# A change to a kernel

A Trainium2 kernel in raw Bass. Each change is traced through the code before it is run; then its result is given, and at the end why.

## The inputs

From the reference program:

~~~python
kernel_name = 'mk_audio_tower_d2_tok_audfeat512_r4_ba1c73'
~~~

The reference program's inputs, by name, type and shape:

~~~text
x: float32 [32, 750, 64]
L0_tok_W: float32 [1024, 128]
L0_tok_b: float32 [128]
L0_tok_gamma: float32 [128]
L0_tok_beta: float32 [128]
L0_attn_A_log: float32 [128, 16]
L0_attn_ln_gamma: float32 [128]
L0_attn_ln_beta: float32 [128]
L0_attn_delta_W: float32 [128, 1]
L0_attn_delta_b: float32 [1]
L0_attn_B_W: float32 [128, 2048]
L0_attn_B_b: float32 [2048]
L0_attn_C_W: float32 [128, 2048]
L0_attn_C_b: float32 [2048]
L0_attn_D_W: float32 [128, 128]
L0_attn_D_b: float32 [128]
L0_attn_D_scale: float32 [128]
L0_attn_key_W: float32 [128, 64]
L0_attn_key_b: float32 [64]
L0_attn_recall_W: float32 [64, 128]
L0_attn_recall_b: float32 [128]
L0_attn_gate_W: float32 [128, 1]
L0_attn_gate_b: float32 [1]
L0_attn_M: float32 [64, 64]
L0_ffn_w_gating: float32 [128, 6]
L0_ffn_gamma: float32 [128]
L0_ffn_w1: float32 [6, 128, 512]
L0_ffn_w2: float32 [6, 512, 128]
L1_attn_qkv_w: float32 [384, 128]
L1_attn_qkv_b: float32 [384]
L1_attn_rpb: float32 [16, 13]
L1_attn_proj_w: float32 [128, 128]
L1_attn_proj_b: float32 [128]
L1_ffn_router_w: float32 [11, 128]
L1_ffn_W1: float32 [6, 128, 341]
L1_ffn_b1: float32 [6, 341]
L1_ffn_W2: float32 [6, 341, 128]
L1_ffn_b2: float32 [6, 128]
~~~

## The kernel

This version passes the check below. Parts that the changes do not touch are left out, as marked.

~~~python
import math
from contextlib import ExitStack
import concourse.bass as bass
from concourse import mybir
def audio_tower(nc, t, out):
    f32 = mybir.dt.float32
    f32r = mybir.dt.float32r
    ALU = mybir.AluOpType
    ACT = mybir.ActivationFunctionType
    AX = mybir.AxisListType.X
    B, L, D = out.shape
    CB = 4
    NCH = B // CB
    NP = NCH // 2
    CT = CB * L
    TOK = B * L
    G = L + 1
    NS = 16
    NE = 6
    HID = 512
    HT = HID // D
    FF = 341
    FT = 3
    FR = FF - 2 * D
    K = 7
    HEADS = 16
    OH = K * HEADS
    NPART = 11
# ... lines 29 to 33 left out
    SCALE = float(D // HEADS) ** -0.5
# ... lines 35 to 45 left out
    with ctx:
        def sb(name, shape, dt=f32):
            return ctx.enter_context(nc.sbuf_tensor("s_" + name, shape, dt))
        def sem(name):
            return ctx.enter_context(nc.semaphore(name))
# ... lines 51 to 83 left out
        psum = ctx.enter_context(nc.psum_tensor("psum", [128, 8, 512], f32))
# ... lines 85 to 93 left out
        def take(*shape, parts=128):
            n = 1
            for s in shape:
                n *= s
            view = R[0:parts, taken[0]:taken[0] + n]
            taken[0] += n
            assert taken[0] <= R_COLS
            if len(shape) > 1:
                ax = "abcd"[:len(shape)]
                view = view.rearrange("p (" + " ".join(ax) + ") -> p " + " ".join(ax),
                                      **{x: s for x, s in zip(ax, shape)})
            return view
        def bank(b, parts=128, n=CT):
            return psum[0:parts, b, 0:n]
        def bank_tm(b):
            return psum[0:L, b, 0:CB * D].rearrange("p (j d) -> p j d", j=CB)
# ... lines 110 to 122 left out
        class Tally:
# ... lines 124 to 128 left out
            def wait(self, apart=False):
                (wait_apart(self.eng, self.sem, self.base + self.n) if apart
                 else self.eng.wait_ge(self.sem, self.base + self.n))
            def loop(self, trips, per):
                start = self.base + self.n
                with self.eng.Fori(0, trips) as i:
                    self.base, self.n = start + i * per, 0
                    yield i
# ... lines 137 to 141 left out
        def fm(tile, c):
            return tile[:, bass.ds(c * CT, CT)]
# ... lines 144 to 156 left out
        def norm_stats(dve, nm, step, src, u, two=False):
# ... lines 158 to 200 left out
        def norm_transposes(pe, nm, u, c, banks):
            for w in range(nm.n):
# ... lines 203 to 208 left out
                for j in range(CB):
                    ins = pe.transpose(psum[:, b, j * L:(j + 1) * L], (xs1 if w else xs)[:, u, j, :], ident[0:L, 0:L])
                ins.then_inc(nm.xT_ready, 1)
        def norm_copies(act, nm, u, c, banks, scale=None, bias=None, dst=xfm, hi=None):
            for w in range(nm.n):
                wait_apart(act, nm.xT_ready, 2 * nm.n + nm.n * c + w + 1)
                b = banks[w if nm.n == 2 else u]
                if w == 0:
                    if nm.n == 1 and hi is not None:
                        act.activation(fm(hi, c), bank(b), ACT.Copy)
                    ins = act.activation(dst[:, u] if dst is lgx else fm(dst, c), bank(b), ACT.Copy)
                else:
                    act.activation(fm(hi, c), bank(b), ACT.Identity, scale=scale, bias=bias)
                    ins = act.activation(fm(xnfm, c), bank(b), ACT.Identity, scale=scale, bias=bias)
# ... lines 223 to 226 left out
        y_fm = take(2, CT)
# ... lines 228 to 250 left out
        split_hi = sb("split_hi", [128, NE * FF], f32r)
        split_lo = sb("split_lo", [128, NE * FF], f32r)
# ... lines 253 to 272 left out
        sig = take(2, CT)
        cF = take(2, CT)
        lgx = take(2, CT)
# ... lines 276 to 298 left out
        before = take(L, parts=L)
# ... lines 300 to 318 left out
        rt_const, token_ready, ones_ready = sem("rt_const"), sem("token_ready"), sem("ones_ready")
        cnt_mm, cum_ready, cnt_read = sem("cnt_mm"), sem("cum_ready"), sem("cnt_read")
        tile_ready, slot_ready, id_ready = sem("tile_ready"), sem("slot_ready"), sem("id_ready")
        w1 = take(NE, HID)
        w2 = take(NE, HT, D)
        XN = take(B, XD, parts=L)
        xt = take(2, XD)
        xeT = take(2, TS)
        ot = take(2, D)
        w12_ready = sem("w12_ready")
        scat_done = sem("scat_done")
        xt_ready = [sem("xt_ready0"), sem("xt_ready1")]
        xT_mm = sem("xT_mm")
        xeT_ready = sem("xeT_ready")
        h_mm = sem("h_mm")
        hid_ready = sem("hid_ready")
        hT_mm = sem("hT_mm")
        hidT_ready = sem("hidT_ready")
        o_mm = sem("o_mm")
        ot_ready = sem("ot_ready")
        ot_stored = [sem("ot_stored0"), sem("ot_stored1")]
        og_ready = [sem("og_ready0"), sem("og_ready1")]
        d_end = taken[0]
        fresh()
        hid = take(2, HID)
        hidT = take(2, HT, TS)
# ... lines 345 to 356 stand in the diff
        v1 = take(NE, FF)
        v2 = take(NE, 2, D)
        v2b = take(NE, D, parts=FR)
        b1b = take(NE, parts=FR)
        b2T = take(NE)
        pwT = take(NE, NPART, parts=CB)
        diag = take(NE, CB, parts=CB)
        ones4 = take(D, parts=CB)
        assert d_end <= W_AT and taken[0] == W_AT + W_COLS
        fresh()
        qkv = take(2, 3, CT)
        prod = take(K, CT)
        S_fm = take(CT, parts=OH)
        P_tm = take(2, CB, OH, parts=L)
        P_fm = take(2, CT, parts=OH)
        pv = take(2, CT)
        pv_t = take(2, CT)
        mx = take(2, CB, HEADS, parts=L)
        sm = take(2, CB, HEADS, parts=L)
        qb = take(1)
        nE = Norm("e", 1)
        wE_ready, qb_ready = sem("wE_ready"), sem("qb_ready")
        qkv_mm, qkv_ready = sem("qkv_mm"), sem("qkv_ready")
        prod_r, S_mm, S_ready = sem("at_prod"), sem("S_mm"), sem("S_ready")
        ST_ready, sub_done, exp_done, P_ready = sem("ST_ready"), sem("sub_done"), sem("exp_done"), sem("P_ready")
        PT_ready, P_fm_ready = sem("PT_ready"), sem("P_fm_ready")
        pb_mm, pb_free = sem("pb_mm"), sem("pb_free")
        proj_mm = sem("proj_mm")
        fh = take(3, FT, CT)
        facc = take(CT)
        ftmp = take(2, CT)
# ... lines 388 to 391 left out
        euler = take(NPART, parts=CB)
        bias_added = sem("bias_added")
        ewp = take(NE, NPART, parts=CB)
# ... lines 395 to 420 left out
        def _(sp):
# ... lines 422 to 432 left out
            sp.dma_start(smallw[:, 0:NE + NPART], t["smallw"]).then_inc(wload, 16)
# ... lines 434 to 456 left out
            for dst, name in ((w_qkv, "w_qkv"), (w_proj, "w_proj"), (sel, "sel"), (spread, "spread"),
                              (rpb_w, "rpb_w"), (posc, "posc")):
# ... lines 459 to 473 left out
            for c in range(NCH):
                if c >= 2:
                    sp.wait_ge(og_ready[c % 2], 16 * (c // 2))
                sp.dma_start(seqs(OG, c), y_rows[c * CT:(c + 1) * CT].rearrange("(b l) d -> l b d", l=L))\
# ... lines 478 to 486 left out
        def _(pool):
# ... lines 488 to 555 left out
                pool.indirect_dma_start(y_rows, bass.IndirectOffsetOnAxis(ap=ids[:, n:n + 1], axis=0),
                                        ot[:, n % 2], None).then_inc(ot_stored[n % 2], 16)
            for u in range(2):
                pool.wait_ge(ot_stored[u], 16 * (NTILE // 2))
            stage_end(pool, 4)
            def rstd_e(c, u):
                wait_apart(pool, nE.var_ready, c + 1)
                norm_pool(pool, nE, step, u, c, nE.rstd_ready, False)
            def add_experts(f, lo, hi, first_wait=None):
                for layer, e, j in FFN[lo:hi]:
                    if (layer, j) == (2, FT - 1):
                        if e == 0 and first_wait is not None:
                            wait_apart(pool, fT_ready, first_wait)
                        wait_apart(pool, fo_free, f * NE + e + 3)
                        if e:
                            wait_apart(pool, facc_add, f * NE + e + 2)
                        a3, t3 = (x.rearrange("p (j l) -> p j l", j=CB) for x in (facc, ftmp[:, e % 2]))
                        other = bb.rearrange("p (j o) -> p j o", o=1).to_broadcast([D, CB, L]) if e == 0 else a3
                        pool.tensor_tensor(a3, t3, other, ALU.add).then_inc(facc_add, 1)
            step.add(pool.memset(euler, math.e))
            step.wait(True)
            def pool_chunk(c, u, att=True, ffn=True, out=True, nxt=True):
                f = c - 1
                if ffn:
                    pool.wait_ge(rt_max, f + 1)
                    pool.tensor_tensor(z[:, 1, 0:NPART], euler, z[:, 0, 0:NPART], ALU.pow).then_inc(rt_exp, 1)
                if att:
# ... lines 583 to 590 stand in the diff
                    for o in range(1, K):
                        wait_apart(pool, pb_free, c * K + o + 1)
# ... lines 593 to 598 stand in the diff
                    norm_pool(pool, nF, step, u, c, nF.rstd_ready, False)
                if ffn:
                    add_experts(f, 27 if att else 17, NF)
            rstd_e(0, 0)
            pool_chunk(0, 0, ffn=False, out=False)
            pool_chunk(1, 1, out=False)
            for c in range(2, NCH - 1):
                pool_chunk(c, c % 2)
            pool_chunk(NCH - 1, 1, nxt=False)
            pool_chunk(NCH, 0, att=False)
            stage_end(pool, 5)
        @block.scalar
        def _(act):
            act.wait_ge(cols_ready, 16)
            act.activation(A_pos[:, :], cols[:, at["A_log"]:at["A_log"] + NS], ACT.Exp).then_inc(prep_act, 1)
            act.sem_inc(y_fm_ready, 2)
            act.sem_inc(nA.xT_free, 2)
            def load_table(func, k):
                act.activation(unused[:, k:k + 1], ident[:, 0:1], func)
            def bias_copy(i):
                for u in range(2):
                    act.wait_ge(y_mm, i * 2 + u + 3)
                    act.wait_ge(yT_ready, i * 2 + u + 1)
                    act.activation(y_fm[:, u], bank(u), ACT.Identity, bias=col("tok_b"), scale=1.0)\
                        .then_inc(y_fm_ready, 1)
            def norms_fm(i):
# ... lines 625 to 659 left out
            def group(tile, u, h):
                return tile[:, u, h * HB * CT:(h + 1) * HB * CT].rearrange("p (s n) -> p s n", s=HB)
# ... lines 662 to 664 left out
            def silus(i, first=False):
                for u in range(2):
                    n = i * 2 + u
                    act.wait_ge(B_free, n + 1)
                    for h in range(NH):
                        wait_apart(act, bc_mm, n * 2 * NH + h + 1)
                        act.activation(group(bufB, u, h), psum[:, h * HB:(h + 1) * HB, 0:CT], ACT.Silu,
# ... lines 672 to 675 left out
                    for h in range(NH):
                        wait_apart(act, bc_mm, n * 2 * NH + NH + h + 1)
                        act.activation(group(bufC, u, h), psum[:, h * HB:(h + 1) * HB, 0:CT], ACT.Silu,
# ... lines 679 to 692 left out
            def gates(i):
                for u in range(2):
                    act.wait_ge(hm_mm, i * 2 + u + 1)
                    act.wait_ge(hm_free, i * 2 + u + 1)
                    act.activation(sig[:, u], bank(2 + u), ACT.Sigmoid, bias=col("gate_b"), scale=1.0)\
# ... lines 698 to 718 left out
            def gelu(t, u):
                act.wait_ge(hT_mm, t + 1)
                act.wait_ge(h_mm, t + 3)
                act.activation(hid[:, u], psum[:, 2 + u, 0:HID], ACT.Gelu).then_inc(hid_ready, 1)
            def rows_out(t, u, stored=None):
# ... lines 724 to 726 left out
                act.activation(ot[:, u], psum[:, 6 + u, 0:D], ACT.Copy).then_inc(ot_ready, 1)
# ... lines 728 to 740 left out
            act.mul(qb, col("qkv_b"), SCALE).then_inc(qb_ready, 1)
            act.wait_ge(qb_ready, 1)
            norm_copies(act, nE, 0, 0, (7, 7))
            act.sem_inc(nF.xT_free, 2)
            act.sem_inc(f_free, 2)
            def gelus(f, lo, hi):
                for layer, e, j in FFN[lo:hi]:
                    if layer == 1:
                        kk = D if j < 2 else FR
                        if j == 0:
                            act.wait_ge(fo_mm, f * NE + e + 1)
                        wait_apart(act, f_mm, (f * NE + e) * FT + j + 1)
                        act.activation(fh[0:kk, e % 3, j], bank(j % 2 if e % 2 == 0 else (j + 1) % 2, kk), ACT.Gelu,
                                       bias=col("b1", 2 * e + j) if j < 2 else b1b[:, e:e + 1], scale=1.0)\
                            .then_inc(f_free, 1)
            def act_chunk(c, u, att=True, ffn=True, nxt=True):
                f = c - 1
                if att:
                    for k, b in enumerate((6, 7, 3)):
                        act.wait_ge(qkv_mm, c * 3 + k + 1)
                        act.activation(qkv[:, u, k], bank(b), ACT.Identity,
                                       bias=qb if k == 0 else col("qkv_b", k),
                                       scale=SCALE if k == 0 else 1.0).then_inc(qkv_ready, 1)
                if ffn:
                    gelus(f, 0, 9)
                else:
                    act.wait_ge(wF_ready, 8 * 16)
                    act.activation(v1_hi[:, :, :], v1, ACT.Copy).then_inc(v1_hi_ready, 1)
                if att:
                    act.wait_ge(S_mm, c + 1)
                    act.activation(S_fm, bank(3, OH), ACT.Copy).then_inc(S_ready, 1)
                    load_table(ACT.Exp, 0)
                    act.wait_ge(sub_done, c + 1)
                    act.activation(P_tm[:, u], P_tm[:, u], ACT.Exp).then_inc(exp_done, 1)
                    if ffn:
                        load_table(ACT.Gelu, 1)
                if ffn:
                    gelus(f, 9, 17)
                if att:
                    act.wait_ge(PT_ready, c + 1)
                    act.activation(P_fm[:, u], bank(3, OH), ACT.Copy).then_inc(P_fm_ready, 1)
                if ffn:
                    gelus(f, 17, NF)
                if att and nxt:
                    norm_copies(act, nE, 1 - u, c + 1, (7, 7))
                if att:
                    norm_copies(act, nF, u, c, (5, 5), dst=xnfm, hi=xn_hi)
            act_chunk(0, 0, ffn=False)
            act_chunk(1, 1)
            for c in range(2, NCH - 1):
                act_chunk(c, c % 2)
            act_chunk(NCH - 1, 1, nxt=False)
            act_chunk(NCH, 0, att=False)
            stage_end(act, 5)
        @block.vector
        def _(dve):
            step = Tally(dve, dve_step)
            dve.wait_ge(wload, N_PREP)
            dve.wait_ge(cols_ready, 16)
            step.add(dve.tensor_tensor(w_D[:, :], wprep[:, 0, :], rows[:, 3, :], ALU.mult))
# ... lines 801 to 814 left out
            dve.tensor_copy(MR[:, :], psum[0:64, 7, 0:D]).then_inc(prep_cp, 1)
            dve.wait_ge(prep_mm, 2)
            step.add(dve.tensor_copy(w_mem[:, :], psum[:, 7, 0:D]))
            dve.tensor_tensor(mem_b[:, :], psum[:, 7, D:D + 1], col("recall_b"), ALU.add).then_inc(prep_read, 1)
# ... lines 819 to 849 left out
            def delta_arg(i):
                for u in range(2):
                    c = i * 2 + u
                    dve.wait_ge(delta_mm, c + 1)
                    dve.tensor_scalar(dl[:, bass.ds(c * CT + 1, CT)], bank(6 + u), col("delta_b"), 0.0, ALU.add, ALU.min)\
# ... lines 855 to 938 left out
            for h in range(NH):
                dve.wait_ge(skip_mm, h + 1)
                y3 = Y[:, h * HB * CT:(h + 1) * HB * CT].rearrange("p (s n) -> p s n", s=HB)
                dve.scalar_tensor_tensor(y3, psum[:, h * HB:(h + 1) * HB, 0:CT], skip_b[:, 0:1], y3, ALU.add, ALU.add)
# ... lines 943 to 946 left out
            def memory_read(i):
                for u in range(2):
# ... lines 949 to 951 left out
                    step.add(dve.scalar_tensor_tensor(cF[:, u], bank(u), mem_b[:, 0:1], sig[:, u], ALU.add, ALU.mult))
# ... lines 953 to 975 left out
            def choose(i):
# ... lines 977 to 980 left out
                step.add(dve.tensor_copy(lg8.rearrange("p (u j) e -> p u (j e)", u=2),
                                         psum[0:L, 6:8, LG0:LG0 + CB * NE]))
# ... lines 983 to 994 left out
            def place(i):
# ... lines 996 to 998 left out
                dve.tensor_tensor(rank, cum8, by_expert(psum[0:L, 0, LG0:LG0 + NE]), ALU.add).then_inc(cnt_read, 1)
# ... lines 1000 to 1035 left out
            tt(over, psum[0:1, 0, LG0:LG0 + NE].rearrange("p (e o) -> p e o", o=1).to_broadcast([1, NE, NTHR]),
# ... lines 1037 to 1065 left out
            tt(r3, r3, r1, ALU.add)
            step.add(dve.tensor_scalar(r3, r3, 1e-9, None, ALU.add))
            step.wait()
            step.add(dve.reciprocal(r3, r3))
            step.wait()
            tt(gate[:, :], r1, r3, ALU.mult)
            stage_end(dve, 3)
            dve.sem_inc(id_ready, 2)
            def tile_in(t, u):
                dve.wait_ge(xT_mm, t + 3)
                dve.tensor_copy(ids[:, bass.ds(t, 1)], xt[:, u, D:D + 1]).then_inc(id_ready, 1)
                dve.wait_ge(h_mm, t + 1)
                dve.tensor_scalar(xeT[:, u], psum[:, u, 0:TS], col("ffn_gamma"), None, ALU.mult).then_inc(xeT_ready, 1)
            def hidden_copy(t, u):
                dve.wait_ge(o_mm, t + 1)
                dve.wait_ge(hT_mm, t + 3)
                dve.tensor_copy(hidT[:, u].rearrange("p j t -> p (j t)"), psum[:, 4 + u, 0:HID]).then_inc(hidT_ready, 1)
            tile_in(0, 0)
            tile_in(1, 1)
            with dve.Fori(1, NTILE // 2) as i:
                for u in range(2):
                    tile_in(i * 2 + u, u)
                    hidden_copy(i * 2 + u - 2, u)
            hidden_copy(NTILE - 2, 0)
            hidden_copy(NTILE - 1, 1)
            stage_end(dve, 4)
            def first_experts(c, u):
# ... lines 1093 to 1101 stand in the diff
                norm_apply(dve, nE, u, c)
            dve.sem_inc(fo_free, 2)
            dve.sem_inc(facc_add, 2)
            for u in range(2):
                dve.sem_inc(out_done[u], 16)
            E0, E1 = K // 2, L - K // 2
            def per_head(x):
                return x.rearrange("p j (h o) -> p j h o", o=1).to_broadcast([L, CB, HEADS, K])
            def windowed(u, o, other, k, op_out):
                q3 = other.rearrange("p (j l) -> p j l", j=CB)
                k3 = qkv[:, u, k].rearrange("p (j l) -> p j l", j=CB)
                o3 = op_out.rearrange("p (j l) -> p j l", j=CB)
                yield o3[:, :, E0:E1], q3[:, :, E0:E1], k3[:, :, o:o + E1 - E0]
                for lo, at_k in ((0, o), (E1, L - K + o)):
                    yield (o3[:, :, lo:lo + E0], q3[:, :, lo:lo + E0],
                           k3[:, :, at_k:at_k + 1].to_broadcast([128, CB, E0]))
            N = slice(0, NPART)
            zz = [z[:, k, N] for k in range(8)]
            s1 = [zs[:, k:k + 1] for k in range(8)]
            def ts(o, a, x, y, p, q=None):
                if q is None:
                    step.add(dve.tensor_scalar(o, a, x, None, p))
                else:
                    step.add(dve.tensor_scalar(o, a, x, y, p, q))
                step.wait()
            def red(o, a, op):
# ... lines 1128 to 1135 left out
            def weigh_experts(f, lo, hi):
                for layer, e, j in FFN[lo:hi]:
                    if (layer, j) == (2, FT - 1):
# ... lines 1139 to 1141 left out
                        dve.tensor_tensor(ftmp[:, e % 2].rearrange("p (j l) -> p j l", j=CB),
                                          bank((2, 4)[e % 2]).rearrange("p (j l) -> p j l", j=CB), w, ALU.mult)\
                            .then_inc(fo_free, 1)
            def store_chunk(g, u, turn):
                dve.wait_ge(fT_ready, g + 1)
                dve.wait_ge(out_done[u], 16 * (turn + 1))
                dve.tensor_tensor(fo[:, u], bank_tm(6), seqs(H, g), ALU.add).then_inc(out_ready, 1)
            def dve_chunk(c, u, turn, att=True, ffn=True, out=True, nxt=True):
                f = c - 1
                if ffn:
                    dve.wait_ge(lgt_mm, f + 1)
                    ts(zz[0], psum[0:CB, 5, 448:448 + NPART], 1.0 / L, None, ALU.mult)
                    red(s1[0], zz[0], ALU.max)
                    dve.tensor_scalar(zz[0], zz[0], s1[0], None, ALU.subtract).then_inc(rt_max, 1)
                if att:
                    dve.wait_ge(qkv_ready, c * 3 + 3)
                    q3, k3 = (qkv[:, u, k].rearrange("p (j l) -> p j l", j=CB) for k in (0, 1))
                    p4 = prod.rearrange("p o (j l) -> p o j l", j=CB)
                    for lo, w0 in ((0, 0), (E1, L - K)):
                        dve.tensor_tensor(
                            p4[:, :, :, lo:lo + E0],
                            q3[:, :, lo:lo + E0].rearrange("p (o j) l -> p o j l", o=1).to_broadcast([D, K, CB, E0]),
                            k3[:, :, w0:w0 + K].rearrange("p j (o l) -> p o j l", l=1).to_broadcast([D, K, CB, E0]),
                            ALU.mult)
                    for o in range(K):
                        dve.tensor_tensor(p4[:, o, :, E0:E1], q3[:, :, E0:E1], k3[:, :, o:o + E1 - E0], ALU.mult)\
                            .then_inc(prod_r, 1)
                if not ffn:
                    dve.wait_ge(v1_hi_ready, 1)
                    dve.tensor_tensor(v1_lo[:, :, :], v1, v1_hi[:, :, :].bitcast(f32), ALU.subtract).then_inc(v1_split, 1)
                if ffn:
                    dve.wait_ge(rt_exp, f + 1)
                    red(s1[1], zz[1], ALU.add)
                    step.add(dve.reciprocal(s1[1], s1[1]))
                    step.wait()
                    ts(zz[1], zz[1], s1[1], None, ALU.mult)
                    first_largest(zz[1], s1[2], zz[2])
                    step.add(dve.scalar_tensor_tensor(zz[3], zz[2], -2.0, zz[1], ALU.mult, ALU.add))
                    step.wait()
                    first_largest(zz[3], s1[3], zz[4])
                    step.add(dve.tensor_tensor(zz[2], zz[2], zz[4], ALU.add))
                    tt(s1[4], s1[2], s1[3], ALU.add)
                    step.add(dve.reciprocal(s1[4], s1[4]))
                    step.wait()
                    step.add(dve.scalar_tensor_tensor(zz[5], zz[2], s1[4], zz[1], ALU.mult, ALU.mult))
                    step.wait()
                    if f == 0:
                        dve.wait_ge(wF_ready, 8 * 16)
                    tt(ewp, pwT, zz[5].rearrange("p (o k) -> p o k", o=1).to_broadcast([CB, NE, NPART]), ALU.mult)
                    red(ewr, ewp, ALU.add)
                    step.add(dve.scalar_tensor_tensor(ewr, ewr, 1e-6, ewr, ALU.is_gt, ALU.mult))
# ... lines 1193 to 1202 stand in the diff
                    dve.wait_ge(ST_ready, c + 1)
# ... lines 1204 to 1209 stand in the diff
                    step.wait()
                    step.add(dve.reciprocal(sm[:, u], sm[:, u]))
                    step.wait()
                    dve.tensor_tensor(p4, p4, per_head(sm[:, u]), ALU.mult).then_inc(P_ready, 1)
                if ffn:
                    dve.wait_ge(ew_mm, f + 1)
                    step.add(dve.tensor_copy(ew, psum[:, 5, 464:464 + NE * CB].rearrange("p (e b) -> p e b", e=NE)))
                    step.wait()
                    step.add(dve.tensor_tensor(ewb, ew, b2T.rearrange("p (e o) -> p e o", o=1).to_broadcast([D, NE, CB]),
                                               ALU.mult))
                    step.wait()
                    dve.tensor_reduce(bb, ewb.rearrange("p e b -> p b e"), AX, ALU.add).then_inc(ew_ready, 1)
# ... lines 1222 to 1227 stand in the diff
                            dve.wait_ge(pv_add, c * (K - 1) + o - 2)
                        dst_t = pv[:, u] if o == 0 else pv_t[:, o % 2]
                        for dst, a, b in windowed(u, o, bank(6 + o % 2), 2, dst_t):
                            ins = dve.tensor_tensor(dst, a, b, ALU.mult)
# ... lines 1232 to 1237 stand in the diff
                    dve.wait_ge(bias_added, c + 1)
                    step.add(dve.tensor_tensor(seqs(H, c), bank_tm(3), seqs(H, c), ALU.add))
                    step.wait(True)
                    norm_stats(dve, nF, step, seqs(H, c), u)
                    if nxt:
                        normed_e(c + 1, 1 - u)
                    dve.wait_ge(nF.rstd_ready, c + 1)
                    norm_apply(dve, nF, u, c)
                if ffn:
                    weigh_experts(f, 27 if att else 17, NF)
                if att:
                    dve.wait_ge(nF.xT_free, c + 3)
                    dve.tensor_tensor(fm(xn_lo, c), fm(xnfm, c), fm(xn_hi, c).bitcast(f32), ALU.subtract)\
# ... lines 1251 to 1257 stand in the diff
            for c in range(2, NCH - 1):
                dve_chunk(c, c % 2, c // 2)
            dve_chunk(NCH - 1, 1, NP - 1, nxt=False)
            dve_chunk(NCH, 0, NP, att=False)
            store_chunk(NCH - 1, 1, NP - 1)
            stage_end(dve, 5)
        @block.tensor
        def _(pe):
            pe.sem_inc(y_mm, 2)
            pe.sem_inc(yT_ready, 2)
            pe.sem_inc(nA.xT_ready, 4)
            pe.sem_inc(yT_free, 2)
            def embed(i):
                for u in range(2):
                    c = i * 2 + u
                    pe.wait_ge(xg_ready[u], 16 * (i + 1))
                    pe.wait_ge(y_fm_ready, c + 1)
                    x4 = xg[:, u].rearrange("p j (b g) -> p j b g", b=CB)
                    for n in range(8):
                        j, h = n // 2, n % 2
                        ins = pe.matmul(bank(u).rearrange("p (b l) -> p b l", b=CB), w_emb[:, j, h, :],
                                        x4[:, j, :, h:h + L], start=(n == 0), stop=(n == 7))
                    ins.then_inc(y_mm, 1)
            def to_tm(i):
                for u in range(2):
                    c = i * 2 + u
# ... lines 1284 to 1291 left out
            def delta(i):
                for u in range(2):
# ... lines 1294 to 1296 left out
                    pe.matmul(bank(6 + u), wprep[:, 1, :], fm(xnfm, c), start=True, stop=True).then_inc(delta_mm, 1)
# ... lines 1298 to 1302 left out
            pe.matmul(psum[0:64, 7, 0:D], wprep[0:64, 4, 0:64], wprep[0:64, 5, :], start=True, stop=True)\
                .then_inc(prep_mm, 1)
            pe.wait_ge(prep_cp, 1)
            pe.matmul(psum[:, 7, 0:D], wprep[0:64, 3, :], MR[:, :], start=True, stop=True)
            pe.matmul(psum[:, 7, D:D + 1], MR[:, :], keyb[:, :], start=True, stop=True).then_inc(prep_mm, 1)
# ... lines 1308 to 1320 left out
            def states(i, s):
                for u in range(2):
# ... lines 1323 to 1325 left out
                    for k in range(2):
                        for h in range(NH):
                            pe.wait_ge(bc_free, n * 2 * NH + k * NH + h + 1)
                            for c in range(h * HB, (h + 1) * HB):
                                a, b = c * CT, (c + 1) * CT
                                pe.matmul(bank(c), w_hi[:, s, u, k, :], xn_lo[:, a:b], start=True, stop=False)
                                pe.matmul(bank(c), w_lo[:, s, u, k, :], xn_hi[:, a:b], start=False, stop=False)
                                ins = pe.matmul(bank(c), w_hi[:, s, u, k, :], xn_hi[:, a:b], start=False, stop=True)
# ... lines 1334 to 1338 left out
            for c in range(NCH):
                pe.matmul(bank(c), w_D[:, :], xfm[:, c * CT:(c + 1) * CT], start=True, stop=False)
            for u in range(2):
                pe.wait_ge(prod_ready, NS - 1 + u)
                for c in range(NCH):
                    ins = pe.matmul(bank(c), ident[:, :], bufC[:, u, c * CT:(c + 1) * CT], start=False, stop=(u == 1))
# ... lines 1345 to 1349 left out
            def read_memory(i):
                for u in range(2):
                    c = i * 2 + u
                    pe.wait_ge(hm_free, c + 1)
                    pe.matmul(bank(u), w_mem[:, :], fm(Y, c), start=True, stop=True)
                    pe.matmul(bank(2 + u), wprep[:, 2, :], fm(Y, c), start=True, stop=True).then_inc(hm_mm, 1)
# ... lines 1356 to 1363 left out
            def logits(i):
                for u in range(2):
# ... lines 1366 to 1368 left out
                    for j in range(CB):
                        ins = pe.matmul(psum[0:L, 6 + u, LG0 + j * NE:LG0 + (j + 1) * NE],
# ... lines 1371 to 1376 left out
            def counts(i, total=False):
                n = psum[0:L, 0, LG0:LG0 + NE]
# ... lines 1379 to 1405 left out
            def tile_in(t, u):
                pe.wait_ge(xt_ready[u], 8 * (t - u) + 16)
                pe.transpose(psum[:, u, 0:TS], xt[:, u, 0:D], ident[:, :]).then_inc(xT_mm, 1)
# ... lines 1409 to 1416 left out
            def layer1(t, u, e):
                pe.wait_ge(xeT_ready, t + 1)
                pe.wait_ge(hid_ready, t + 1)
                pe.matmul(psum[:, 2 + u, 0:HID], xeT[:, u], w1[:, bass.ds(e, 1), :].rearrange("p a h -> p (a h)"),
                          start=True, stop=True).then_inc(h_mm, 1)
            def turn(t, u):
                pe.wait_ge(hid_ready, t + 3)
                for j in range(HT):
                    ins = pe.transpose(psum[:, 4 + u, j * TS:(j + 1) * TS], hid[:, u, j * D:(j + 1) * D], ident[:, :])
                ins.then_inc(hT_mm, 1)
            def layer2(t, u, e):
                pe.wait_ge(hidT_ready, t + 1)
                pe.wait_ge(ot_ready, t + 1)
                for j in range(HT):
                    ins = pe.matmul(psum[:, 6 + u, 0:D], hidT[:, u, j], w2[:, bass.ds(e, 1), j].rearrange("p a d -> p (a d)"),
# ... lines 1432 to 1436 left out
            def moe_step(t, u, more=True):
# ... lines 1438 to 1441 left out
                turn(t - 1, 1 - u)
# ... lines 1443 to 1451 left out
            turn(0, 0)
# ... lines 1453 to 1457 left out
            turn(NTILE - 1, 1)
# ... lines 1459 to 1466 left out
            def ffn(f, lo, hi):
                for layer, e, j in FFN[lo:hi]:
                    kk = D if j < 2 else FR
                    if layer == 1:
                        if (e, j) == (0, 0):
                            pe.wait_ge(xf_split, f + 1)
                        pe.wait_ge(f_free, (f * NE + e) * FT + j + 1)
                        o = bank(j % 2 if e % 2 == 0 else (j + 1) % 2, kk)
                        w_hi_, w_lo_ = v1_hi[:, e, j * D:j * D + kk], v1_lo[:, e, j * D:j * D + kk]
                        pe.matmul(o, w_hi_, fm(xn_lo, f), start=True, stop=False)
                        pe.matmul(o, w_lo_, fm(xn_hi, f), start=False, stop=False)
                        pe.matmul(o, w_hi_, fm(xn_hi, f), start=False, stop=True).then_inc(f_mm, 1)
                    else:
                        if j == 0:
                            pe.wait_ge(fo_free, f * NE + e + 1)
                            pe.wait_ge(f_free, 2 + (f * NE + e) * FT + FT)
                        w = v2[:, e, j, :] if j < 2 else v2b[:, e, :]
                        ins = pe.matmul(bank((2, 4)[e % 2]), w, fh[0:kk, e % 3, j], start=(j == 0), stop=(j == FT - 1))
                        if j == FT - 1:
                            ins.then_inc(fo_mm, 1)
            def result_tm(g):
                pe.wait_ge(facc_add, g * NE + NE + 2)
                for j in range(CB):
                    ins = pe.transpose(bank_tm(6)[:, j, :], facc[:, j * L:(j + 1) * L], ident[:, :])
                ins.then_inc(fT_ready, 1)
            def pe_chunk(c, u, att=True, ffn_=True, out=True, nxt=True):
                f = c - 1
                if att:
                    pe.wait_ge(nE.xT_free, c + 3)
                    for k, b in enumerate((6, 7, 3)):
                        pe.matmul(bank(b), w_qkv[:, k, :], fm(xfm, c), start=True, stop=True).then_inc(qkv_mm, 1)
                if ffn_:
                    pe.wait_ge(srep_ready, f + 1)
# ... lines 1500 to 1513 stand in the diff
                    wait_apart(pe, wc_ready, f + 1)
                    pe.matmul(psum[:, 5, 464:464 + NE * CB], ones4, ewd.rearrange("p e b -> p (e b)"),
                              start=True, stop=True).then_inc(ew_mm, 1)
                    ffn(f, 9, 11)
                if att:
                    pe.wait_ge(S_ready, c + 1)
                    for j in range(CB):
                        ins = pe.transpose(psum[0:L, 5, j * OH:(j + 1) * OH], S_fm[:, j * L:(j + 1) * L],
                                           ident[0:OH, 0:OH])
                    ins.then_inc(ST_ready, 1)
                if ffn_:
                    ffn(f, 11, 17)
                if att:
                    pe.wait_ge(P_ready, c + 1)
                    for j in range(CB):
                        ins = pe.transpose(psum[0:OH, 3, j * L:(j + 1) * L], P_tm[:, u, j], ident[0:L, 0:L])
                    ins.then_inc(PT_ready, 1)
                if ffn_:
                    ffn(f, 17, 19)
                if att:
                    pe.wait_ge(P_fm_ready, c + 1)
                    for o in range(K):
                        if o >= 2:
                            pe.wait_ge(pb_free, c * K + o - 1)
                        elif o == 0 and out:
                            pe.wait_ge(out_ready, c - 1)
                        pe.matmul(bank(6 + o % 2), spread[:, o, :], P_fm[:, u], start=True, stop=True).then_inc(pb_mm, 1)
                        if ffn_:
                            ffn(f, 19 + o, 20 + o)
                    if ffn_:
                        ffn(f, 26, 28)
                    pe.wait_ge(pv_add, c * (K - 1) + K - 1)
# ... lines 1546 to 1549 left out
                    if ffn_:
                        ffn(f, 28, 34)
                    if nxt:
                        norm_transposes(pe, nE, 1 - u, c + 1, (7, 7))
                    if ffn_:
                        ffn(f, 34, NF)
                    norm_transposes(pe, nF, u, c, (5, 5))
                elif ffn_:
                    ffn(f, 19, NF)
            pe_chunk(0, 0, ffn_=False, out=False)
# ... lines 1560 to 1564 left out
            pe_chunk(NCH - 1, 1, nxt=False)
            pe_chunk(NCH, 0, att=False)
# ... lines 1567 to 1569 left out
def kernel(**inp):
# ... lines 1571 to 1574 left out
    B, S, C = a["x"].shape
    L = (S - 16) // 8 + 1
    G, D, CB, NS, NE, K, HEADS = L + 1, 128, 4, 16, 6, 7, 16
    f = np.float32
    def c_(x):
        return np.ascontiguousarray(x)
    t = {}
    x = a["x"][:, :G * 8].reshape(B // CB, CB, G, 512).transpose(0, 3, 1, 2)
    t["xg"] = c_(x.reshape(B // CB, 4, 128, CB * G).transpose(0, 2, 1, 3))
    w = a["L0_tok_W"].reshape(C, 2, 8, D).transpose(2, 0, 1, 3).reshape(4, 128, 2, D)
    t["w_emb"] = c_(w.transpose(1, 0, 2, 3))
    one = lambda k: a[k].reshape(D, 1)
    b1 = a["L1_ffn_b1"]
    t["cols"] = c_(np.concatenate([
        one("L0_tok_b"), one("L0_attn_ln_gamma"), one("L0_attn_ln_beta"), one("L0_attn_D_b"),
        one("L0_attn_D_scale"), one("L0_attn_recall_b"), one("L0_ffn_gamma"),
        a["L1_attn_qkv_b"].reshape(3, D).T, a["L0_attn_A_log"], a["L0_attn_B_b"].reshape(D, NS),
        a["L0_attn_C_b"].reshape(D, NS), b1[:, :2 * D].reshape(NE * 2, D).T,
        np.broadcast_to(a["L0_attn_delta_b"].reshape(1, 1), (D, 1)),
        np.broadcast_to(a["L0_attn_gate_b"].reshape(1, 1), (D, 1))], axis=1))
    t["rows"] = c_(np.broadcast_to(np.stack([a["L0_tok_gamma"], a["L0_tok_beta"], a["L1_attn_proj_b"],
                                             a["L0_attn_D_scale"]])[None], (128, 4, D)))
    t["ident"] = np.eye(128, dtype=f)
    t["w_full"] = c_(np.stack([a["L0_attn_D_W"], np.broadcast_to(a["L0_attn_delta_W"], (D, D)),
                               np.broadcast_to(a["L0_attn_gate_W"], (D, D))], axis=1))
    t["key_WT"] = c_(a["L0_attn_key_W"].T)
    t["M_T"] = c_(a["L0_attn_M"].T)
    t["recall_W"] = a["L0_attn_recall_W"]
    t["key_b"] = a["L0_attn_key_b"].reshape(64, 1)
    t["smallw"] = c_(np.concatenate([a["L0_ffn_w_gating"], a["L1_ffn_router_w"].T], axis=1))
    t["prio"] = c_(np.broadcast_to(np.arange(16, 0, -1).astype(f)[None], (128, 16)))
# ... lines 1606 to 1611 left out
    XROWS = NE // 2 * RX + spare * 128
    t["x_init"] = np.zeros((XROWS, D + 4), f)
    t["x_init"][:, D] = TOK + np.arange(XROWS)
    empty = NE // 2 * RX + 128 * np.maximum(np.arange(NTILE) - TOK // 128, 0)
    t["token"] = np.zeros((L, B, 4), f)
    t["token"][:, :, 0] = np.arange(B)[None] * L + np.arange(L)[:, None]
    s = np.where(np.arange(NE) % 2 == 0, 1, -1)
    low = np.arange(NE) // 2 * RX
    first_n = np.where(s > 0, low - 1, -(low + RX)).astype(f)
    t["before"] = np.triu(np.ones((L, L), f), 1)
    t["first_n"] = np.zeros((L, NE), f)
    t["first_n"][0] = first_n
    t["sign"] = c_(np.broadcast_to(s.astype(f)[None], (L, NE)))
    t["thr"] = (first_n[:, None] + 128 * np.arange(NTHR)[None]).astype(f)[None]
    t["tile_no"] = np.arange(NTILE).astype(f)[None]
    t["tile_at"] = (np.where(s > 0, low, low + RX - 128)[None] - empty[:, None]
                    + 128 * s[None] * np.arange(NTILE)[:, None]).astype(f)[None]
    t["tile_rest"] = empty.astype(f)[None]
    rest = np.ones((L, NE, 8), f)
    rest[:, :, 0] = 0
    t["rest"] = rest
    bw = a["L0_attn_B_W"].reshape(D, D, NS).transpose(2, 0, 1)
    cw = a["L0_attn_C_W"].reshape(D, D, NS).transpose(2, 0, 1)
    t["wBC"] = c_(np.stack([bw, cw], axis=2).reshape(NS // 2, 2, D, 2, D).transpose(0, 2, 1, 3, 4))
    t["w1"] = c_(a["L0_ffn_w1"].transpose(1, 0, 2))
    t["w2"] = c_(a["L0_ffn_w2"].reshape(NE, 4, D, D).transpose(2, 0, 1, 3))
# ... lines 1638 to 1649 stand in the diff
    v = a["L1_ffn_W1"]
    t["v1"] = c_(v.transpose(1, 0, 2))
    t["v2"] = c_(a["L1_ffn_W2"][:, :2 * D].reshape(NE, 2, D, D).transpose(2, 0, 1, 3))
    t["v2b"] = c_(a["L1_ffn_W2"][:, 2 * D:].transpose(1, 0, 2))
    t["b1b"] = c_(b1[:, 2 * D:].T)
    t["b2T"] = c_(a["L1_ffn_b2"].T)
    parts = [(6,), (5, 1), (4, 2), (4, 1, 1), (3, 3), (3, 2, 1), (3, 1, 1, 1), (2, 2, 2), (2, 2, 1, 1),
             (2, 1, 1, 1, 1), (1, 1, 1, 1, 1, 1)]
    pw = np.zeros((11, NE), f)
    for i, p in enumerate(parts):
        for j, q in enumerate(p):
            pw[i, j] = q / 6
    t["pwT"] = c_(np.broadcast_to(pw.T[None], (CB, NE, 11)))
    t["diag"] = c_(np.broadcast_to(np.eye(CB, dtype=f)[:, None, :], (CB, NE, CB)))
    t["ones4"] = np.ones((CB, D), f)
    nc = bacc.Bacc("TRN2", target_bir_lowering=False, num_devices=1)
    f32 = mybir.dt.float32
    aps = {k: nc.dram_tensor("in_" + k, v.shape, f32, kind="ExternalInput").ap() for k, v in t.items()}
    out = nc.dram_tensor("out_0", (B, L, D), f32, kind="ExternalOutput").ap()
    audio_tower(nc, aps, out)
    r = run_bass_kernel_spmd(nc, [{"in_" + k: v for k, v in t.items()}], core_ids=[0])
    return r.results[0]["out_0"]
~~~

## The check

Each version is built for the chip and then run in the instruction-level simulator with its race detector on. The run must end, and the outputs must be finite and agree with the reference within bounds. A version can fail by a data race, a semaphore race, a deadlock, NaN or inf, wrong values, a read of memory that it has not written, or a refusal by the build. The simulator fills memory that was never written with NaN and refuses most reads of bytes that still belong to an earlier tile. The race detector takes semaphore waits and drains, with what follows from them, as order. Queue order serves between TensorE's matmuls and transposes, except in the row-tile case below; on another engine it does not order a compute instruction's write after an earlier compute instruction's read, whatever the distance. It also counts as data races, when nothing orders them, two engines on one PSUM bank and 32-partition quadrant, reads included; two matmuls from different row tiles of one tiling mode into one bank and quadrant; and two Pool instructions in which different Q7 cores both read or both write the same 16 partitions, the cores being counted from each operand's start partition. A wait on an engine's compute instruction covers its earlier compute instructions. Most reads of SBUF or PSUM bytes last written under another tensor's name are refused, padding included.

## Change 1, to the kernel above

~~~diff
--- before.py
+++ after.py
@@ -345,12 +345,12 @@
         assert taken[0] <= 6 * CT
         taken[0] = R_COLS - B * D
         OG = take(B, D, parts=L)
-        W_COLS = 3 * D + D + K * OH + K * D + OH + CT + NE * FF + 3 * NE * D + NE + NE + NE * NPART + NE * CB + D
+        W_COLS = 3 * D + D + K * 2 * HEADS + K * D + OH + CT + NE * FF + 3 * NE * D + NE + NE + NE * NPART + NE * CB + D
         W_AT = R_COLS - B * D - W_COLS
         taken[0] = W_AT
         w_qkv = take(3, D)
         w_proj = take(D)
-        sel = take(K, OH)
+        sel = take(K, 2 * HEADS)
         spread = take(K, D, parts=OH)
         rpb_w = take(OH, parts=K)
         posc = take(CT, parts=K)
@@ -583,8 +583,6 @@
                     wait_apart(pool, nE.xs_ready, c + 1)
                     h = seqs(H, c)
                     pool.tensor_tensor(h, h, rows[0:L, 2:3, :].to_broadcast([L, CB, D]), ALU.add).then_inc(bias_added, 1)
-                if att and nxt:
-                    rstd_e(c + 1, 1 - u)
                 if ffn:
                     add_experts(f, 0, 17, c - 1 if out else None)
                 if att:
@@ -593,6 +591,8 @@
                         pool.tensor_tensor(pv[:, u], pv[:, u], pv_t[:, o % 2], ALU.add).then_inc(pv_add, 1)
                         if o < K - 1:
                             wait_apart(pool, pv_add, c * (K - 1) + o)
+                    if nxt:
+                        rstd_e(c + 1, 1 - u)
                     if ffn:
                         add_experts(f, 17, 27)
                     wait_apart(pool, nF.var_ready, c + 1)
@@ -1093,9 +1093,11 @@
                 dve.wait_ge(og_ready[u], 8 * (c - u) + 16)
                 g = gate[:, bass.ds(c * CB, CB)].rearrange("p (j o) -> p j o", o=1).to_broadcast([L, CB, D])
                 step.add(dve.tensor_tensor(seqs(OG, c), seqs(OG, c), g, ALU.mult))
+                yield
                 step.wait()
                 step.add(dve.tensor_tensor(seqs(H, c), seqs(H, c), seqs(OG, c), ALU.add))
-                step.wait(True)
+                yield
+                step.wait()
                 norm_stats(dve, nE, step, seqs(H, c), u)
             def normed_e(c, u):
                 dve.wait_ge(nE.rstd_ready, c + 1)
@@ -1193,10 +1195,6 @@
                     step.wait()
                     dve.tensor_tensor(ewd, diag, ewr.rearrange("p (e o) -> p e o", o=1).to_broadcast([CB, NE, CB]),
                                       ALU.mult).then_inc(wc_ready, 1)
-                if att and nxt:
-                    first_experts(c + 1, 1 - u)
-                if out:
-                    store_chunk(c - 2, u, turn - 1)
                 if att:
                     s4 = psum[0:L, 5, 0:CB * OH].rearrange("p (j o h) -> p j h o", j=CB, o=K)
                     p4 = P_tm[:, u].rearrange("p j (o h) -> p j h o", o=K)
@@ -1204,6 +1202,8 @@
                     step.add(dve.tensor_reduce(mx[:, u], s4, AX, ALU.max))
                     step.wait()
                     dve.tensor_tensor(p4, s4, per_head(mx[:, u]), ALU.subtract).then_inc(sub_done, 1)
+                if out:
+                    store_chunk(c - 2, u, turn - 1)
                 if att:
                     dve.wait_ge(exp_done, c + 1)
                     step.add(dve.tensor_reduce(sm[:, u], p4, AX, ALU.add))
@@ -1222,6 +1222,7 @@
                     dve.wait_ge(ew_ready, f + 1)
                     weigh_experts(f, 0, 17)
                 if att:
+                    ahead = first_experts(c + 1, 1 - u) if nxt else iter(())
                     for o in range(K):
                         dve.wait_ge(pb_mm, c * K + o + 1)
                         if o >= 3:
@@ -1232,6 +1233,8 @@
                         ins.then_inc(pb_free, 1)
                         if ffn:
                             weigh_experts(f, 17 + o, 18 + o)
+                        if o in (1, 3, 5):
+                            next(ahead, None)
                     if ffn:
                         weigh_experts(f, 24, 27)
                     dve.wait_ge(proj_mm, c + 1)
@@ -1251,7 +1254,8 @@
                         .then_inc(xf_split, 1)
                     dve.tensor_reduce(srep, fm(xnfm, c).rearrange("p (b l) -> p b l", b=CB), AX, ALU.add)\
                         .then_inc(srep_ready, 1)
-            first_experts(0, 0)
+            for _ in first_experts(0, 0):
+                pass
             normed_e(0, 0)
             dve_chunk(0, 0, 0, ffn=False, out=False)
             dve_chunk(1, 1, 0, out=False)
@@ -1500,14 +1504,19 @@
                     pe.matmul(psum[0:CB, 5, 448:448 + NPART], srep, smallw[:, NE:NE + NPART], start=True, stop=True)\
                         .then_inc(lgt_mm, 1)
                     ffn(f, 0, 2)
-                for o in range(K):
-                    if att:
+                if ffn_:
+                    ffn(f, 2, 9)
+                if att:
+                    def quarter(q):
+                        return psum[32 * q:min(32 * q + 32, OH), 3, 0:CT]
+                    for q in range(4):
+                        m = min(32, OH - 32 * q)
+                        pe.matmul(quarter(q), rpb_w[:, 32 * q:32 * q + m], posc, start=True, stop=False)
+                    for o in range(K):
+                        m = min(32, OH - 32 * (o % 4))
                         pe.wait_ge(prod_r, c * K + o + 1)
-                        pe.matmul(bank(3, OH), sel[:, o, :], prod[:, o], start=(o == 0), stop=False)
-                    if ffn_:
-                        ffn(f, 2 + o, 3 + o)
-                if att:
-                    pe.matmul(bank(3, OH), rpb_w, posc, start=False, stop=True).then_inc(S_mm, 1)
+                        ins = pe.matmul(quarter(o % 4), sel[:, o, 0:m], prod[:, o], start=False, stop=(o + 4 >= K))
+                    ins.then_inc(S_mm, 1)
                 if out:
                     result_tm(c - 2)
                 if ffn_:
@@ -1638,12 +1647,16 @@
     t["w_qkv"] = c_(a["L1_attn_qkv_w"].reshape(3, D, D).transpose(2, 0, 1))
     t["w_proj"] = c_(a["L1_attn_proj_w"].T)
     head = np.arange(D) // (D // HEADS)
-    sel = np.zeros((D, K, K * HEADS), f)
+    sel = np.zeros((D, K, 2 * HEADS), f)
+    spread = np.zeros((K * HEADS, K, D), f)
+    rpb_w = np.zeros((K, K * HEADS), f)
     for o in range(K):
-        sel[np.arange(D), o, o * HEADS + head] = 1
-    t["sel"] = sel
-    t["spread"] = c_(sel.transpose(2, 1, 0))
-    t["rpb_w"] = c_(np.stack([a["L1_attn_rpb"][:, c:c + K].T.reshape(-1) for c in range(K)]))
+        at_o = 2 * HEADS * (o % 4) + HEADS * (o // 4)
+        sel[np.arange(D), o, HEADS * (o // 4) + head] = 1
+        spread[at_o + head, o, np.arange(D)] = 1
+        for c in range(K):
+            rpb_w[c, at_o:at_o + HEADS] = a["L1_attn_rpb"][:, c + o]
+    t["sel"], t["spread"], t["rpb_w"] = sel, spread, rpb_w
     pos = np.arange(L)
     first = np.clip(pos - K // 2, 0, L - K) - pos + K - 1
     t["posc"] = c_(np.tile((first[None] == np.arange(K)[:, None]).astype(f), (1, CB)))
~~~

### Trace

1. The hunks in order.
- H1: `sel` shrinks from [128,7,112] to [128,7,32]; `W_COLS` falls by 560 columns, so `W_AT` rises by 560.
- H2/H3: Pool's `rstd_e(c+1)` moves behind the `pv_add` loop (nE.var_ready, nE.rstd_ready).
- H4: `first_experts` becomes a generator with two yields; `step.wait(True)` becomes `step.wait()`.
- H5/H6: on DVE the early `first_experts` call goes; `store_chunk` moves behind `sub_done` (bank 6, `out_ready`).
- H7/H8: `ahead` is stepped at o = 1, 3, 5 of the pb loop.
- H9: the prologue runs the generator to its end.
- H10: on PE, `ffn(f,2,9)` runs in one piece; bank 3 is written in four quarters, the rpb matmuls first with start=True; `S_mm` sits on the last sel matmul.
- H11: host layout of `sel`, `spread`, `rpb_w`.

2. Layout (H10, H11). `at_o` = 32(o%4)+16(o//4) gives 0, 32, 64, 96, 16, 48, 80 for o = 0..6. These are seven disjoint blocks of 16 that cover 0..111. For o=3, m=16, and `sel[:,3,0:16]` holds its ones at column `head`, landing on partitions 96..111. For o=4, m=32, the ones sit at 16+head and land on 16..31. The other half of each slice adds zeros. The softmax view "(j o h)" sees permuted blocks of 16, which max and sum ignore. `spread` reads row `at_o+head`, and `rpb_w[c, at_o+h]` = rpb[h, c+o] as before. The values agree.

3. PSUM flags. The Trainium skill page "PSUM — Partial Sum Buffer" states that a first matmul clears written-bits over its bank and only the quadrants it writes. The four start=True matmuls write partitions 0-31, 32-63, 64-95 and 96-111, one quadrant each, so none clears another's bits. The stop flags fall on o = 3..6, which are quarters 3, 0, 1, 2, one each. Output starts 0/32/64/96 are column tiles. All operands start at partition 0, so the K=7 matmuls share row tile 0. The accumulation is sound.

4. Bank 3 before the rpb matmuls: who last touched it? In `pe_chunk(c)` the qkv matmul k=2 writes `bank(3)` and increments `qkv_mm` to 3c+3. ScalarE then reads it: `act.activation(qkv[:, u, k], bank(b), ...)`, incrementing `qkv_ready` to 3c+3. In the old code, the first S write came after `pe.wait_ge(prod_r, c*K+1)`. DVE increments `prod_r` only after `dve.wait_ge(qkv_ready, c * 3 + 3)`, so the overwrite followed the read. In the new code the four `pe.matmul(quarter(q), rpb_w..., start=True)` stand before any `prod_r` wait. Does another wait order them after the ScalarE read?

5. Chunk 0, `pe_chunk(0, 0, ffn_=False, out=False)`. The PE sequence is `wait_ge(nE.xT_free, 3)`, three qkv matmuls, both `ffn_` blocks skipped, then the four rpb matmuls. No wait stands between them. The `xT_free` wait precedes the qkv matmuls and cannot cover a read of their result. ScalarE waits for `qkv_mm` >= 3 and reads partitions 0..127 of bank 3, while PE overwrites 0..111 with the position bias. Nothing orders the PE write against the ScalarE read, on any schedule. That is a write against a read of the same bytes, and two engines on one bank and quadrant. PE issues straight on while ScalarE has three activations to run, so V in `qkv[:,0,2]` is probably corrupted too; the unordered pair is met before any output is compared.

6. Middle chunks, c >= 1. ScalarE runs the three qkv copies before `gelus(f, 0, 9)`. If an entry of FFN[0:9] waits on an `f_free` count from those gelus, the wait covers the earlier ScalarE reads. For f=0, (e=0, j=2) needs `f_free` >= 3, which after the preset 2 is the first gelu. FFN's order is in lines left out. Later chunks are therefore likely ordered, and chunk 0 is the exposed one.

7. The `ffn(f,2,9)` move. The matmuls lose their interleaved `prod_r` waits. They keep their own waits on `f_free`. Any `fo_free` needed from `weigh_experts` of the same f would also have blocked the old order, since `weigh_experts(f,0,17)` follows `ST_ready` in both versions. `prod_r` depends on `qkv_ready` and, through DVE order, on `lgt_mm`, both ahead of this block. No cycle forms.

8. `store_chunk` move. It reads bank 6 after `fT_ready` >= g+1. PE's next write of bank 6, the spread matmul at o=0, waits for `out_ready` >= c-1, which for c=2 is 1, raised by `store_chunk(0)`. DVE now waits `ST_ready` first; on PE, `result_tm(c-2)` precedes the ST transposes and needs only `facc_add` of f-1. Pool's `add_experts(..., c-1)` waits on `fT_ready`, unchanged. For `dve_chunk(NCH, att=False)` the store still runs. This closes on the `out_ready` wait.

9. Generator order. At o=1 DVE waits `og_ready` and scales OG; at o=3 it does `step.wait()` and adds into H(c+1); at o=5 it does `step.wait()` and `norm_stats`. The third `next` runs to the end. The Tally count only grows, so each wait covers the preceding write. `step.wait()` uses the same semaphore and value as the apart form. The trips are unrolled Python calls, so the counts stay static.

10. Deadlock between Pool and DVE? Pool now does `pv_add` for o = 1..6, each after `pb_free` >= cK+o+1, then waits `nE.var_ready` >= c+2. DVE at o>=3 waits `pv_add` >= 6c+o-2, which needs only earlier `pb_free` increments. `norm_stats` at o=5 comes before o=6, so var_ready is raised before Pool needs it. DVE's `normed_e(c+1)` waits `rstd_ready` >= c+2 after `proj_mm`, which needs `pv_add` >= 6c+6, raised before `rstd_e`. Pool's `add_experts(f,17,27)` follows `rstd_e` and needs `weigh_experts(f,24,27)`, which precedes `normed_e`. The bodies of `norm_stats` and `norm_pool` are left out. On the printed lines the chain is acyclic.

11. Space and loads. The assert `taken[0] == W_AT + W_COLS` holds, since both shrink by 560, and `d_end <= W_AT` gains room. The DMA shapes [128,7,32], [112,7,128] and [7,112] match the host arrays. All views lie inside the one tensor R.

12. Weighing. Steps 2, 3 and 7 to 11 close. Step 5 does not: in chunk 0 the start=True rpb matmuls overwrite bank 3 with no wait on `qkv_ready` or `prod_r`, unordered with ScalarE's read of V. This holds on every schedule and comes before any wrong value could show at the output. A build refusal of the quarter matmuls is not supported by the printed lines. The forecast is a data race on PSUM bank 3.

Verdict before the run: it fails with a data race (chance of passing: 3 in 100).

### Result

The version failed with a data race.

~~~text
PsumBankConflict: PSUM bank conflict (core 0): Activation READ(psum) and the earlier PE WRITE(psum) both use PSUM bank 3, partitions 0-31, and nothing orders them: the earlier instruction is PE instruction #1382 and engine Activation is only synchronized with PE instructions through #1381.
Prior Instruction I-6241 :  PE Matmult out=[dt.float32@psum_set+1536:[[4096, 32], [1, 368]]] in=[dt.float32@s_R_set+20397:[[29441, 7], [1, 368]], dt.float32@s_R_set+20285:[[29441, 7], [1, 32]]] start_tensor_calc=True stop_tensor_calc=False tile_size=(32, 32) tile_position=(0, 0) 
Current Instruction I-1867 : ACT Activation wait:S[qkv_mm]>=3 out=[dt.float32@s_R_set+736:[[29441, 128], [1, 368]]] in=[dt.float32@psum_set+1536:[[4096, 128], [1, 368]], dt.float32@s_cols_set+9:[[72, 128], [1, 1]], 1, 0] func=ActivationFunctionType.Identity  update:S[qkv_ready]++1
~~~

## Trying a fix

Step 5 found it: `PE instruction #1382` is the first `rpb_w` matmul (out `psum_set+1536`, 32 partitions), and the ScalarE copy behind `S[qkv_mm]>=3` has no order with it. PE must wait for `qkv_ready` at `c * 3 + 3` before the four `start=True` matmuls.

~~~diff
--- before.py
+++ after.py
@@ -1510,4 +1510,5 @@
                     def quarter(q):
                         return psum[32 * q:min(32 * q + 32, OH), 3, 0:CT]
+                    pe.wait_ge(qkv_ready, c * 3 + 3)
                     for q in range(4):
                         m = min(32, OH - 32 * q)
~~~

ScalarE raises `qkv_ready` to `c * 3 + 3` with the copy that reads bank 3, so the wait puts every quarter's first write behind that read. The copies need only `qkv_mm`, already issued, so no cycle arises, and the next increments need a later PE matmul. The remaining risk is a second fault hidden so far: the delayed `first_experts` and `rstd_e` rest on bodies that are left out. That risk looks small. Chance of passing: 85 in 100.

The patched version passed the check.

The run confirms that the wait on `qkv_ready` orders the pair in the message, and the moved hunks pass together (the patched version was not run on a chip). It cures the fault. It gives up only the overlap of the bias matmuls with the V copy, which was the race itself. A wait on `prod_r` for `c * K + 1` at the same place would also serve. The forecast's remaining risk rested on left-out bodies, as it says.

## Why change 1 failed

The Trainium skill page "PSUM — Partial Sum Buffer" gives the deciding rule: guard PSUM by bank and quadrant with a semaphore between engines. Before the change, the wait on `prod_r` stood ahead of the first S write and carried the order through DVE's own wait on `qkv_ready`.

A chip would be harmed (not run). That page states that overlapping accesses raise a collision error and that the colliding reader mostly gets wrong data. By the code, a write that lands first replaces V on partitions 0-111 with the position bias.

The trace in hindsight. Steps 4 and 5 decided it, and both hold. Step 6 rested on the left-out `FFN` order. The failing run stopped in chunk 0 and the patched version waits in all chunks with attention, so whether later chunks were exposed stays open. Step 11 gives a wrong reason for a right result: `W_COLS` falls by 560 and `W_AT` rises by 560, so neither side of the assert `taken[0] == W_AT + W_COLS` shrinks. Step 9's `wait_apart` and step 10's `norm_stats`, `norm_pool` and `proj_mm` lines also rested on left-out code. The patched version keeps the start/stop flags, the layout, the single `S_mm` increment and the moves of steps 7 to 11, and it passed, which settles those doubts for the simulator. The build accepted the quarter matmuls.

To carry over. When a matmul moves ahead of a semaphore wait, find the last read or write of its PSUM bank and quadrants by another engine and check which wait still covers that access. Do this for each variant of the chunk, since a first chunk that skips blocks also skips their waits.
